# A change to a kernel

A Trainium2 kernel in raw Bass. Each change is traced through the code before it is run; then its result is given, and at the end why.

## The inputs

From the reference program:

~~~python
kernel_name = 'mk_metaformer_d1_conv_nchw256_r2_0886f8'
~~~

The reference program's inputs, by name, type and shape:

~~~text
x: float32 [16, 128, 32, 32]
L0_conv_w_qkv: float32 [768, 128]
L0_conv_w_out: float32 [128, 256]
L0_conv_b_out: float32 [128]
L0_ffn_Wr: float32 [128, 8]
L0_ffn_br: float32 [8]
L0_ffn_W1: float32 [8, 128, 128]
L0_ffn_b1: float32 [8, 128]
L0_ffn_g1: float32 [8, 128]
L0_ffn_be1: float32 [8, 128]
L0_ffn_m1: float32 [8, 128]
L0_ffn_v1: float32 [8, 128]
L0_ffn_W2: float32 [8, 128, 128]
L0_ffn_b2: float32 [8, 128]
L0_ffn_g2: float32 [8, 128]
L0_ffn_be2: float32 [8, 128]
L0_ffn_m2: float32 [8, 128]
L0_ffn_v2: float32 [8, 128]
L0_ffn_Wo: float32 [8, 128, 128]
L0_ffn_bo: float32 [8, 128]
~~~

## The kernel

This version passes the check below. Parts that the changes do not touch are left out, as marked.

~~~python
from contextlib import ExitStack
import numpy as np
import concourse.bass as bass
from concourse import mybir
F32 = mybir.dt.float32
F32R = mybir.dt.float32r
ALU = mybir.AluOpType
ACT = mybir.ActivationFunctionType
AX = mybir.AxisListType
IMAGES, C, SIDE = 16, 128, 32
PIXELS = SIDE * SIDE
CHUNKS = PIXELS // 128
# ... lines 13 to 20 left out
CONSTANTS = {MINUS_HALF: -0.5, BN_EPS_K: BN_EPS, ONE_C: 1.0 / C, MINUS_ONE: -1.0}
TWO_MEAN, DIFFERENCE, SQUARES, BETWEEN, MINUS_MEAN, WITHIN, VARIANCE = range(7)
SHIFT, RSTD = range(2)
OF_X, OF_X1 = slice(0, 1), slice(1, 2)
def wait(engine, semaphore, count):
    if not isinstance(count, int) or count > 0:
        engine.wait_ge(semaphore, count)
def at(t, n):
    return isinstance(t, int) and t == n
def metaformer_kernel(nc, x, w_qkv, w_out, b_out, Wr, br, W1, W2, Wo, small, bo, ident_in, heads_in, out):
# ... lines 31 to 36 left out
    LAST_PIECES = [slice(0, BANK), slice(BANK, BANK + 256), slice(BANK + 256, PIXELS)]
    MIDDLE = 6
    CONSTANTS_SET = 8 + len(CONSTANTS)
    x1_dram = nc.dram_tensor("x1_scratch", [IMAGES, C, PIXELS], F32, kind="Internal").ap()
    rows_dram = nc.dram_tensor("rows_scratch", [IMAGES + 4, 1, 3 * PIXELS], F32, kind="Internal").ap()
    route_dram = nc.dram_tensor("route_scratch", [EXPERTS, PIXELS], F32, kind="Internal").ap()
    with ExitStack() as ctx:
# ... lines 44 to 56 left out
        bo_sb = sb("bo_sb", [EXPERTS, C])
        bo_full = sb("bo_full", [EXPERTS, C])
        wr_sb = sb("wr_sb", [C, EXPERTS])
        br_sb = sb("br_sb", [128, EXPERTS])
        feat = sb("feat", [128, CHUNKS, C])
# ... lines 62 to 65 left out
        wqkv_sb = sb("wqkv_sb", [128, 6, C])
        wout_sb = sb("wout_sb", [C, LATENT])
        bout_sb = sb("bout_sb", [C, 1])
        wkT_hi = sb("wkT_hi", [C, LATENT], F32R)
        wkT_lo = sb("wkT_lo", [C, LATENT], F32R)
# ... lines 71 to 76 left out
        xT = sb("xT", [128, CHUNKS, C])
        x1T = sb("x1T", [128, CHUNKS, C])
# ... lines 79 to 82 left out
        x_res = [sb(f"x_res{p}", [C, PIXELS]) for p in range(2)]
        sb("spacer", [128, 56])
        xn_hi = [sb(f"xn_hi{p}", [C, PIXELS], F32R) for p in range(2)]
        xn_lo = [sb(f"xn_lo{p}", [C, PIXELS], F32R) for p in range(2)]
# ... lines 87 to 92 left out
        gT = sb("gT", [C, LATENT])
        y_sb = sb("y_sb", [128, 2, C])
        mT_hi = sb("mT_hi", [C, C], F32R)
        mT_lo = sb("mT_lo", [C, C], F32R)
        xn2T = sb("xn2T", [128, CHUNKS, C])
# ... lines 98 to 100 left out
        st = sb("st", [128, 2, CHUNKS, 6])
        terms = sb("terms", [128, 7, 2, CHUNKS])
        norms = sb("norms", [128, 4, 2, 2, CHUNKS])
        p_tok, p_chan, p_k, p_e, p_g = banks(0, 2), banks(2, 2), banks(4, 2), banks(6, 1), banks(7, 1)
        k_out = [p_k, p_tok]
        p_late = banks(6, 2)
# ... lines 107 to 110 left out
        r0_spread, r_loaded, x_scaled = sem("r0_spread"), sem("r_loaded"), sem("x_scaled")
# ... lines 112 to 114 left out
        in_loaded = [sem(f"in_loaded{r}") for r in range(4)]
# ... lines 116 to 122 left out
        mean_done, wk_centred, w_centred, wout_spread = sem("mean_done"), sem("wk_centred"), sem("w_centred"), sem("wout_spread")
# ... lines 124 to 126 left out
        k_done, tx_done, y_done = sem("k_done"), sem("tx_done"), sem("y_done")
# ... lines 128 to 131 left out
        copy1_done, copy2_done = sem("copy1_done"), sem("copy2_done")
        g_moved, max_done, negmax_done = sem("g_moved"), sem("max_done"), sem("negmax_done")
        rsum_done, y_moved, stats1_done, m_lo_done = sem("rsum_done"), sem("y_moved"), sem("stats1_done"), sem("m_lo_done")
        x1_done, xn_lo_done, stats2_done, norm2_first = sem("x1_done"), sem("xn_lo_done"), sem("stats2_done"), sem("norm2_first")
        stats_done = [stats1_done, stats2_done]
        sums_done, terms_done, var_done = sem("sums_done"), sem("terms_done"), sem("var_done")
        rstd_done, ln_done = sem("rstd_done"), sem("ln_done")
        norm2_middle = sem("norm2_middle")
        norm2_last, feat_done = sem("norm2_last"), sem("feat_done")
        def rounds(engine, step):
            def valid(t):
                return dict(s=t + 3 < IMAGES, n=t + 2 < IMAGES, a=t + 1 < IMAGES, c=t >= 1, f=t >= 2, d=t >= 3)
            for t in range(4):
                step(t, t, **valid(t))
            with engine.Fori(0, 2) as i:
                for t in range(4, 8):
# ... lines 148 to 154 stand in the diff
            return 4 * u - 4 * r + 16
        def stored_count(index, q):
            return 8 * index - 8 * q + 16
        featT = xT[:].rearrange("p n c -> p (n c)")
        logits = sb("logits", [128, CHUNKS, EXPERTS])
        top = sb("top", [128, CHUNKS])
        shifted = sb("shifted", [128, CHUNKS, EXPERTS])
        grown = sb("grown", [128, CHUNKS, EXPERTS])
        total = sb("total", [128, CHUNKS])
        share = sb("share", [128, CHUNKS])
        route = sb("route", [128, EXPERTS, CHUNKS])
        routeT = sb("routeT", [EXPERTS, PIXELS])
        route_rows = heads[0:EXPERTS * CHUNKS, :]
        bias_out = x1T[:].rearrange("p n c -> p (n c)")
        sb("spacer_experts", [128, 104])
        xs_in = [sb(f"xs_in{p}", [C, PIXELS]) for p in range(2)]
        xs_hi = [sb(f"xs_hi{p}", [C, PIXELS], F32R) for p in range(2)]
        xs_lo = [sb(f"xs_lo{p}", [C, PIXELS], F32R) for p in range(2)]
# ... lines 173 to 176 left out
        feat_most = sb("feat_most", [C, PIXELS])
# ... lines 178 to 180 left out
        x_in = [route_all[:, 6], route_all[:, 7], z2_early[0], z2_early[1]]
        x_tokens = [xT[:], as_tokens(4), xs_in[1][:].rearrange("p (n c) -> p n c", c=C), as_tokens(5)]
        x1_tokens = [x1T[:], w_raw[:, 2]]
        def rstd_rows(t):
            return xs_in[0][:] if isinstance(t, int) and t < 4 else w_raw[:, 0].rearrange("p e h -> p (e h)")
# ... lines 186 to 215 left out
        def exists(s):
            return not isinstance(s, int) or 0 <= s < SLOTS
        block = ctx.enter_context(nc.Block())
        @block.sync
        def _(sp):
            sp.dma_start(ident[:], ident_in).then_inc(ident_loaded, 16)
            sp.dma_start(x_in[0][:, 0:BANK], x[0][:, 0:BANK]).then_inc(x0_loaded, 16)
            sp.dma_start(x_in[0][:, BANK:PIXELS], x[0][:, BANK:PIXELS]).then_inc(in_loaded[0], 16)
# ... lines 224 to 228 left out
            sp.dma_start(x_in[1], x[1]).then_inc(in_loaded[1], 16)
# ... lines 230 to 234 left out
            for u in (2, 3):
                sp.dma_start(x_in[u], x[u]).then_inc(in_loaded[u], 16)
            def load_rows(b):
                sp.wait_ge(xs_made, b)
                sp.dma_start(rows[:].rearrange("p (k c) -> p k c", k=2),
                             rows_dram[b + 4].rearrange("o (k c) -> o k c", k=3)[:, 0:3:2, :].to_broadcast([128, 2, PIXELS])
                             ).then_inc(rows_loaded, 16)
            def store_rows(index, q):
                sp.wait_ge(rows_moved, index + 1)
                sp.dma_start(rows_dram[index].rearrange("o (r c) -> (o r) c", c=128), rows_out[q][:]).then_inc(rows_stored[q], 16)
            def step(t, r, s, n, a, c, f, d):
                p = r % 2
                q = 1 - p
                store_rows(t, p)
                if a:
                    sp.wait_ge(rows_stored[p], stored_count(t, p))
                    wait(sp, x_scaled, t)
                    if at(t, 0):
                        sp.wait_ge(by_head_done, 2)
                    if not isinstance(t, int):
                        sp.wait_ge(w_split, 2)
                    sp.dma_start(rstd_rows(t), rows_dram[t, 0:1, PIXELS:2 * PIXELS].to_broadcast([128, PIXELS])).then_inc(r_loaded, 16)
                if not isinstance(t, int) or t >= 2:
# ... lines 258 to 265 stand in the diff
                    load_rows(0)
                    sp.dma_start(xs_in[0][:], x1_dram[0]).then_inc(xs_loaded[0], 16)
                if at(t, IMAGES - 1):
                    sp.wait_ge(rows_stored[1], stored_count(5, 1))
                    sp.wait_ge(x1_stored[1], 16)
                    sp.wait_ge(g_done, IMAGES - 1)
                    sp.dma_start(xs_in[1][:], x1_dram[1]).then_inc(xs_loaded[1], 16)
                if not isinstance(t, int) or t >= 2:
                    sp.wait_ge(x1t_done, t - 1)
                sp.dma_start(x_res[p][:], x[t]).then_inc(res_loaded[p], 16)
                if c:
                    sp.wait_ge(x1_done, t)
                    sp.dma_start(x1_dram[t - 1], x_res[q][:]).then_inc(x1_stored[q], 16)
                if at(t, IMAGES - 2):
                    load_rows(1)
            rounds(sp, step)
# ... lines 282 to 306 left out
            with sp.Fori(0, IMAGES // 2 - 1) as i:
                for p in range(2):
                    load(2 * i + (2 + p), p)
            sp.wait_ge(out_done, IMAGES - 1)
            sp.dma_start(out[IMAGES - 2], x_res[0][:]).then_inc(out_stored[0], 16)
            sp.wait_ge(out_stored[0], 16 * (IMAGES // 2))
            for n, px in enumerate(LAST_PIECES):
                sp.wait_ge(last_done, n + 1)
                sp.dma_start(out[IMAGES - 1][:, px], x_res[1][:, px]).then_inc(out_stored[n % 2], 16)
            sp.wait_ge(out_stored[0], 16 * (IMAGES // 2 + 2))
            sp.wait_ge(out_stored[1], 16 * (IMAGES // 2))
        @block.tensor
        def _(pe):
            def step(t, r, s, n, a, c, f, d):
                p = r % 2
                q = 1 - p
# ... lines 323 to 330 stand in the diff
                    pe.wait_ge(by_head_moved, 1)
                    turn_rows(-1, 3, p_e)
                    turn_x(2, 2, 1)
                if at(t, 1):
                    pe.wait_ge(w1_shifted, 1)
                    pe.wait_ge(cols_done, 1)
                    spread_scales(p_chan, S2)
                if c:
                    pe.wait_ge(g_moved, t)
                    heads_out()
                if f:
                    pe.wait_ge(x1_done, t - 1)
                    turn(p_chan, lambda n: x_res[p][:, 128 * n:128 * (n + 1)]).then_inc(x1t_done, 1)
                if s and not at(t, 0):
                    turn_x(t + 3, (r + 3) % 4, 2 * t + 1)
                if at(t, IMAGES - 1):
                    pe.wait_ge(exp_done, 2 * t + 1)
                    pe.wait_ge(xs_lo_done, 1)
                    half_layer1(p_k, 0, 0)
                if c:
                    pe.wait_ge(y_moved, t)
# ... lines 352 to 356 left out
                if at(t, IMAGES - 1):
                    half_layer1(p_k, 0, 1).then_inc(l1_done, 1)
                if c:
                    pe.wait_ge(m_lo_done, t)
                    wait(pe, copy2_done, t - 1)
# ... lines 362 to 374 left out
            def turn_x(u, k, exponentials):
                pe.wait_ge(in_loaded[k], in_count(u, k))
                pe.wait_ge(exp_done, exponentials)
                pe.wait_ge(copy1_done, u)
                turn(p_k, lambda n: x_in[k][:, 128 * n:128 * (n + 1)]).then_inc(tx_done, 1)
            def product_by_head(j):
                pe.wait_ge(w_centred, 1)
                pe.wait_ge(wout_spread, j + 1)
                pe.matmul((p_e, p_g)[j], wqkv_sb[:, 4 + j, :], wout_by_head[:, j].rearrange("p h c -> p (h c)"),
                          start=True, stop=True).then_inc(by_head_done, 1)
# ... lines 385 to 391 left out
            def add_m(q):
                for n in range(2):
                    px = slice(BANK * n, BANK * (n + 1))
# ... lines 395 to 398 left out
            def turn_rows(t, k, bank):
                pe.wait_ge(ln_done, t + 3)
                wait(pe, rows_moved, t + 1)
# ... lines 402 to 405 left out
            def keep_running(count):
                for _ in range(count):
                    pe.matmul(p_late[:, 0:128], minus_mean[:], minus_mean[:], start=True, stop=True)
# ... lines 409 to 418 left out
                mm.then_inc(shift_done, 1)
            def shifts_through_wo():
                pe.wait_ge(t2_ready, 1)
                pe.wait_ge(by_head_moved, 2)
                for e in range(EXPERTS):
                    mm = pe.matmul(p_g[0:EXPERTS, 256:384], t2_diag[:].rearrange("p e f -> p (e f)")[:, 8 * e:8 * (e + 1)],
                                   w_raw[:, 2, e, :], start=e == 0, stop=e == EXPERTS - 1)
                mm.then_inc(wo_t2_done, 1)
            def turn(dst, chunk):
                return turn_part(dst, 128, chunk)
            def turn_part(dst, rows, chunk, first=0, last=CHUNKS):
                for n in range(first, last):
                    mm = pe.transpose(dst[0:rows, 128 * n:128 * (n + 1)], chunk(n), ident[:])
                return mm
            def k_half(t, p, j):
                half = slice(128 * j, 128 * (j + 1))
# ... lines 435 to 441 stand in the diff
                        pe.wait_ge(copy1_done, min(t + 3, IMAGES) if isinstance(t, int) else t + 3)
                for n in range(2):
                    px = slice(BANK * n, BANK * (n + 1))
                    if at(t, 0) and (j, n) == (0, 1):
                        pe.wait_ge(xn_lo_done, 1)
                    for w, xs in ((wkT_hi, xn_hi), (wkT_lo, xn_hi), (wkT_hi, xn_lo)):
                        mm = pe.matmul(k_out[j][:, px], w[:, half], xs[p][:, px],
                                       start=w is wkT_hi and xs is xn_hi, stop=xs is xn_lo)
                    mm.then_inc(k_done, 1)
            def turn_e(t, i):
                if i == 0:
                    pe.wait_ge(exp_done, 2 * t + 2)
                    pe.wait_ge(rows_moved, t + 1)
                if i == 3:
                    pe.wait_ge(e_moved, 4 * t + 1)
                for n in range(2):
# ... lines 458 to 462 left out
            def add_g(t, r, i):
# ... lines 464 to 466 left out
                for n in range(2):
                    chunk = 2 * i + n
                    mm = pe.matmul(p_g[:, 0:LATENT], x_tokens[r][:, chunk, :], ekT[:, chunk, :],
# ... lines 470 to 472 left out
            def layer(dst, which, e, hi, lo, first, last):
                for w, part in ((w_hi, hi), (w_lo, hi), (w_hi, lo)):
                    for n in range(2):
                        px = slice(BANK * n, BANK * (n + 1))
# ... lines 477 to 479 left out
            def half_layer1(dst, s, n):
                px = slice(BANK * n, BANK * (n + 1))
# ... lines 482 to 485 left out
            def half_layer2(n):
                px = slice(BANK * n, BANK * (n + 1))
# ... lines 488 to 493 left out
            def layer1(s, k, image):
# ... lines 495 to 497 left out
                wait(pe, h1_lo_done, s - 1)
                layer(z1[k % 2], 0, e, xs_hi[p], xs_lo[p], True, True).then_inc(l1_done, 1)
            def layer2(s, k):
                pe.wait_ge(h1_lo_done, s + 1)
                if isinstance(s, int) and s <= EARLY:
                    wait(pe, z2_moved, s)
# ... lines 504 to 509 left out
            def layer3(s, k, image):
# ... lines 511 to 513 left out
                if isinstance(s, int) and s == L3_LAG:
# ... lines 515 to 517 left out
                if isinstance(s, int) and s == SLOTS - 1 + L3_LAG:
                    for n in range(2):
                        px = slice(BANK * n, BANK * (n + 1))
# ... lines 521 to 525 left out
                else:
                    layer(y, 2, e, h2_hi[r], h2_lo[r], e == 0, e == EXPERTS - 1).then_inc(l3_done, 1)
            pe.wait_ge(const_set, 1)
            keep_running(6)
            pe.wait_ge(ident_loaded, 16)
            pe.wait_ge(x0_loaded, 16)
            turn_part(p_k, 128, lambda n: x_in[0][:, 128 * n:128 * (n + 1)], 0, 4).then_inc(x0_turned, 1)
            pe.wait_ge(in_loaded[0], 16)
            turn_part(p_k, 128, lambda n: x_in[0][:, 128 * n:128 * (n + 1)], 4, CHUNKS).then_inc(tx_done, 1)
            keep_running(5)
            pe.wait_ge(attn_w, 4 * 16)
            for j in range(2):
                mm = pe.transpose(p_chan[:, BANK + 128 * j:BANK + 128 * (j + 1)],
                                  wout_sb[:, 128 * j:128 * (j + 1)], ident[:])
            mm.then_inc(wT_done, 1)
            pe.wait_ge(wk_centred, 1)
# ... lines 542 to 555 stand in the diff
            pe.wait_ge(g_moved, IMAGES)
            heads_out()
            pe.wait_ge(x1_done, IMAGES - 1)
            half_layer1(p_k, 1, 0)
            half_layer1(p_k, 1, 1).then_inc(l1_done, 1)
            pe.wait_ge(y_moved, IMAGES)
            turn_rows(IMAGES, 0, p_g)
            for j in range(2):
                mm = pe.matmul(p_g[:, 256:384], wqkv_sb[:, j, :], y_sb[:, j, :], start=j == 0, stop=j == 1)
            mm.then_inc(m_done, 1)
            pe.wait_ge(copy2_done, IMAGES - 1)
            half_layer2(0)
            pe.wait_ge(m_lo_done, IMAGES)
            add_m(1)
            half_layer2(1).then_inc(l2_done, 1)
            pe.wait_ge(x1_done, IMAGES)
            turn(p_late, lambda n: x_res[1][:, 128 * n:128 * (n + 1)]).then_inc(x1t_done, 1)
# ... lines 573 to 576 left out
            layer1_into(p_k, 2)
            pe.wait_ge(feat_done, IMAGES - 1)
            turn(p_chan, lambda n: feat[:, n, :]).then_inc(turned, 1)
            pe.wait_ge(rows_moved, IMAGES + 3)
            layer1_into(p_late, 3)
            layer2(2, 2)
            pe.wait_ge(feat_most_moved, 1)
            pe.wait_ge(norm2_first, IMAGES - SHARED)
            pe.wait_ge(norm2_middle, 1)
            pe.wait_ge(norm2_last, IMAGES)
            turn(p_chan, lambda n: xn2T[:, n, :]).then_inc(last_turned, 1)
            pe.wait_ge(h1_lo_done, 3)
            layer1_into(p_k, 4)
            pe.wait_ge(h1_lo_done, 4)
            pe.wait_ge(feat_moved, 1)
            for n in range(CHUNKS):
                mm = pe.matmul(p_late[:, EXPERTS * n:EXPERTS * (n + 1)], featT[:, 128 * n:128 * (n + 1)], wr_sb[:], start=True, stop=True)
# ... lines 594 to 599 left out
            turn(p_late, lambda n: route[:, 0, n:n + 1].to_broadcast([128, 128])).then_inc(spread, 1)
            pe.wait_ge(h1_lo_done, 5)
            turn(p_k, lambda n: route[:, 1, n:n + 1].to_broadcast([128, 128])).then_inc(spread, 1)
            pe.wait_ge(z2_moved, EARLY)
            turn(p_tok, lambda n: route[:, 2, n:n + 1].to_broadcast([128, 128])).then_inc(spread, 1)
# ... lines 605 to 611 left out
            layer1_into(p_late, 5)
# ... lines 613 to 627 left out
        def _(act):
            def expert_weights_high(k):
                nc.scalar.copy(w_hi[:, k].rearrange("p e h -> p (e h)"),
                               w_raw[:, k].rearrange("p e h -> p (e h)")).then_inc(w_hi_done, 1)
            def step(t, r, s, n, a, c, f, d):
                p = r % 2
                q = 1 - p
                if c:
                    act.wait_ge(g_done, t)
                    wait(act, y_done, t - 1)
                    nc.scalar.copy(gT[:], p_g[:, 0:LATENT]).then_inc(g_moved, 1)
# ... lines 639 to 643 left out
                if at(t, 0):
                    move_by_head(1)
                    copy_x(2, 2)
                if f:
                    act.wait_ge(x1t_done, t - 1)
                    wait(act, norm2_last, t - 3)
                    if at(t, 3):
                        act.wait_ge(w_split, 1)
                    nc.scalar.copy(x1_tokens[p], p_chan.rearrange("p (n c) -> p n c", c=C)).then_inc(copy2_done, 1)
                if c:
                    act.wait_ge(m_done, t)
                    wait(act, mx_done, t - 1)
                    nc.scalar.copy(mT_hi[:], p_g[:, 256:384]).then_inc(m_hi_done, 1)
                move_e(t, r, 0)
                move_e(t, r, 1)
                if s and not at(t, 0):
                    copy_x(t + 3, (r + 3) % 4)
                if at(t, IMAGES - 2):
                    first_xs_high(0)
                if at(t, IMAGES - 1):
                    h1_high(0, 0, p_k)
                    norm2_high(t - 3, q)
                if a and not at(t, 0):
                    high_part(t, (r + 1) % 4, q)
# ... lines 668 to 675 stand in the diff
                    act.wait_ge(w1_shifted, 1)
                    expert_weights_high(0)
# ... lines 678 to 688 stand in the diff
                nc.scalar.copy(xn_hi[q][:], x_in[k]).then_inc(xn_hi_done, 1)
            def norm2_high(image, q):
                act.wait_ge(ln_done, image + 6)
                act.wait_ge(feat_done, image)
                k = (image + 3) % 4
                for n in range(norm2_split(image)):
                    ins = nc.scalar.activation(xn2T[:, n, :], x1_tokens[q][:, n, :], ACT.Identity,
                                               bias=norms[:, k, SHIFT, 1, n:n + 1], scale=norms[:, k, RSTD, 1, n:n + 1])
                ins.then_inc(norm2_first, 1)
            def move_by_head(j):
                act.wait_ge(by_head_done, j + 1)
                nc.scalar.copy(by_head[:, j], (p_e, p_g)[j]).then_inc(by_head_moved, 1)
            def spread_wout(j):
                act.wait_ge(wT_done, 1)
                for h in range(4):
                    ins = nc.scalar.activation(wout_by_head[:, j, h], p_chan[:, BANK + 128 * j:BANK + 128 * (j + 1)], ACT.Identity,
                                               scale=heads[:, HEAD_DIM * h:HEAD_DIM * h + 1])
                ins.then_inc(wout_spread, 1)
            def move_rows(index, q, bank):
                act.wait_ge(rows_turned, index + 1)
                if not isinstance(index, int) or index >= 2:
# ... lines 710 to 712 left out
            def first_xs_high(b):
                act.wait_ge(xs_made, b + 1)
                nc.scalar.copy(xs_hi[b][:], xs_in[b][:]).then_inc(xs_hi_done, 1)
            def move_e(t, r, i):
                act.wait_ge(e_done, 4 * t + i + 1)
                if i == 0:
                    act.wait_ge(ln_done, t + 1)
                    wait(act, g_done, t)
# ... lines 721 to 725 left out
            def exp_half(t, p, j):
                act.wait_ge(negmax_done, 2 * t + j + 1)
                if j == 0:
                    wait(act, e_done, 4 * t)
                if j == 0:
                    wait(act, rsum_done, t - 1)
                nc.scalar.activation(ek[j], k_out[j], ACT.Exp, bias=negmax[:, j:j + 1],
                                     accum_out=sums[p][:, j:j + 1]).then_inc(exp_done, 1)
            def h1_high(s, k, src=None):
                r = k % 2
                act.wait_ge(l1_done, s + 1)
                wait(act, l2_done, s - 1)
                nc.scalar.activation(h1_hi[r][:], z1[r] if src is None else src, ACT.Relu).then_inc(h1_hi_done, 1)
            def z2_out(s):
                act.wait_ge(l2_done, s + 1)
                nc.scalar.copy(z2_early[s], z2).then_inc(z2_moved, 1)
            def keep_spread(e, src):
                act.wait_ge(spread, e + 1)
                if e < 2:
                    act.wait_ge(h2w_done, e + 1)
                nc.scalar.copy(route_all[:, e, :], src).then_inc(spread_moved[e], 1)
            def h2_high(s, k):
                r = k % RING
                act.wait_ge(h2w_done, s + 2 if at(s, EARLY - 1) else s + 1)
                wait(act, l3_done, s - RING + 1)
                nc.scalar.copy(h2_hi[r][:], h2w[r]).then_inc(h2_hi_done, 1)
            act.wait_ge(x0_turned, 1)
            nc.scalar.copy(x_tokens[0][:, 0:4, :], p_k[:, 0:BANK].rearrange("p (n c) -> p n c", c=C)).then_inc(x0_copied, 1)
            act.wait_ge(tx_done, 1)
            nc.scalar.copy(x_tokens[0][:, 4:CHUNKS, :], p_k[:, BANK:PIXELS].rearrange("p (n c) -> p n c", c=C)).then_inc(copy1_done, 1)
# ... lines 756 to 766 stand in the diff
            act.wait_ge(g_done, IMAGES)
            act.wait_ge(y_done, IMAGES - 1)
            nc.scalar.copy(gT[:], p_g[:, 0:LATENT]).then_inc(g_moved, 1)
            move_rows(IMAGES, 0, p_e)
            act.wait_ge(x1t_done, IMAGES - 1)
            act.wait_ge(norm2_first, IMAGES - 3 - SHARED)
            act.wait_ge(norm2_last, IMAGES - 3)
            nc.scalar.copy(x1T[:], p_tok).then_inc(copy2_done, 1)
            act.wait_ge(m_done, IMAGES)
            move_rows(IMAGES + 1, 1, p_g)
            act.wait_ge(mx_done, IMAGES - 1)
            nc.scalar.copy(mT_hi[:], p_g[:, 256:384]).then_inc(m_hi_done, 1)
            h1_high(1, 1, p_k)
            z2_out(0)
            act.wait_ge(x1t_done, IMAGES)
            nc.scalar.copy(xT[:], p_late).then_inc(copy2_done, 1)
# ... lines 783 to 801 left out
            nc.scalar.copy(route_rows, p_chan[0:EXPERTS * CHUNKS, 0:128]).then_inc(routeT_moved, 1)
# ... lines 803 to 805 left out
            keep_spread(0, p_late)
            h2_high(1, 1)
            keep_spread(1, p_k)
            act.wait_ge(bias_done, 1)
            nc.scalar.copy(bias_out, y).then_inc(bias_moved, 1)
# ... lines 811 to 814 left out
            def slot(s, k, image):
# ... lines 816 to 819 left out
                if k % EXPERTS == 4 and exists(s + EXPERTS):
                    p = 1 - k // EXPERTS
                    act.wait_ge(xs_made, image + 2)
                    wait(act, l1_done, s - 4)
                    nc.scalar.copy(xs_hi[p][:], xs_in[p][:]).then_inc(xs_hi_done, 1)
            slots(act, slot)
        @block.vector
        def _(dve):
            flat = [w_raw[:, k].rearrange("p e h -> p (e h)") for k in range(3)]
            def step(t, r, s, n, a, c, f, d):
                p = r % 2
                q = 1 - p
                for j in range(2):
                    head_max(t, j)
                if c:
                    dve.wait_ge(exp_done, 2 * t)
                    nc.vector.reciprocal(rsum[:], sums[q][:]).then_inc(rsum_done, 1)
                    dve.wait_ge(rsum_done, t)
                    dve.wait_ge(y_done, t)
                    wait(dve, m_done, t - 1)
                    for j in range(2):
# ... lines 841 to 852 stand in the diff
                    dve.wait_ge(shift_done, 1)
                    dve.wait_ge(scaled, 1)
                    nc.vector.tensor_tensor(flat[0], flat[0], p_chan, ALU.add).then_inc(w1_shifted, 1)
# ... lines 856 to 861 stand in the diff
                    dve.wait_ge(mx_done, t)
                    dve.wait_ge(res_loaded[q], 8 * t + (0 if q else 8))
                    nc.vector.scalar_tensor_tensor(out=x_res[q][:], in0=p_chan, scalar=bout_sb[:, 0:1], in1=x_res[q][:],
                                                   op0=ALU.add, op1=ALU.add).then_inc(x1_done, 1)
                if a:
                    dve.wait_ge(xn_hi_done, t + 2)
                    nc.vector.tensor_tensor(xn_lo[q][:], x_in[(r + 1) % 4], xn_hi[q][:].bitcast(F32), ALU.subtract).then_inc(xn_lo_done, 1)
                if s:
                    halves(0, x_tokens[(r + 3) % 4], t + 3)
                if at(t, IMAGES - 1):
                    h1_low(0, 0, p_k)
                    statistics(IMAGES, OF_X1)
                    norm2_part(IMAGES - 3, x1_tokens[1])
            def scale_first(half):
                px = slice(BANK * half, BANK * (half + 1))
                dve.wait_ge(r0_spread, half + 1)
                nc.vector.tensor_tensor(x_in[0][:, px], x_in[0][:, px], p_tok[:, px], ALU.mult).then_inc(x0_scaled, 1)
            def centre(k, n, order):
                nc.vector.tensor_reduce(w_mean[:, k:k + n], wqkv_sb[:, k:k + n, :], AX.X, ALU.add).then_inc(mean_done, 1)
                dve.wait_ge(mean_done, 2 * order + 1)
                nc.vector.tensor_scalar(w_mean[:, k:k + n], w_mean[:, k:k + n], 1.0 / C, None, ALU.mult).then_inc(mean_done, 1)
                dve.wait_ge(mean_done, 2 * order + 2)
                return nc.vector.tensor_tensor(wqkv_sb[:, k:k + n, :], wqkv_sb[:, k:k + n, :],
                                               w_mean[:, k:k + n].unsqueeze(2).to_broadcast([128, n, C]), ALU.subtract)
            def scale_weights(k):
                dve.wait_ge(expert_w, 6 * 16)
                dve.wait_ge(bcast_done, k + 1)
                nc.vector.tensor_tensor(flat[k], flat[k], p_chan, ALU.mult).then_inc(scaled, 1)
            def halves(k, tokens, image):
                halves_part(k, tokens, image, 0, CHUNKS).then_inc(stats_done[k], 1)
            def halves_part(k, tokens, image, first, last):
                dve.wait_ge((copy1_done, copy2_done)[k], image + 1)
# ... lines 894 to 904 left out
            def statistics(t, ks):
                h, o = st[:, ks], terms[:, :, ks]
                if ks.start == 0:
                    dve.wait_ge(stats_done[0], t + 3)
                if ks.stop == 2:
                    dve.wait_ge(stats_done[1], t - 2)
                wait(dve, ln_done, t + 2)
                nc.vector.tensor_tensor(o[:, TWO_MEAN], h[:, :, :, 1], h[:, :, :, 4], ALU.add)
                nc.vector.tensor_tensor(o[:, DIFFERENCE], h[:, :, :, 1], h[:, :, :, 4], ALU.subtract)
                nc.vector.tensor_tensor(o[:, SQUARES], h[:, :, :, 2], h[:, :, :, 5], ALU.add).then_inc(sums_done, 1)
                dve.wait_ge(sums_done, t + 3)
                nc.vector.scalar_tensor_tensor(out=o[:, BETWEEN], in0=o[:, DIFFERENCE], scalar=0.25, in1=o[:, DIFFERENCE],
                                               op0=ALU.mult, op1=ALU.mult)
                nc.vector.tensor_scalar(o[:, MINUS_MEAN], o[:, TWO_MEAN], -0.5, None, ALU.mult)
                nc.vector.scalar_tensor_tensor(out=o[:, WITHIN], in0=o[:, SQUARES], scalar=1.0 / C, in1=eps[:, ks],
                                               op0=ALU.mult, op1=ALU.add).then_inc(terms_done, 1)
                dve.wait_ge(terms_done, t + 3)
                nc.vector.tensor_tensor(o[:, VARIANCE], o[:, WITHIN], o[:, BETWEEN], ALU.add).then_inc(var_done, 1)
            def head_max(t, j):
# ... lines 924 to 927 left out
                wait(dve, exp_done, 2 * t + j - 1)
                nc.vector.tensor_scalar(negmax[:, j:j + 1], rawmax[:, j, 0:1], rawmax[:, j, 1:2], -1.0,
                                        ALU.max, ALU.mult).then_inc(negmax_done, 1)
            def h1_low(s, k, src=None):
                r = k % 2
                dve.wait_ge(h1_hi_done, s + 1)
                nc.vector.scalar_tensor_tensor(out=h1_lo[r][:], in0=z1[r] if src is None else src, scalar=0.0, in1=h1_hi[r][:].bitcast(F32),
                                               op0=ALU.max, op1=ALU.subtract).then_inc(h1_lo_done, 1)
            def weigh(s, k):
                e = k % EXPERTS
                z, weights = z2, route_all[:, e, :]
                if isinstance(s, int) and s < EARLY:
# ... lines 940 to 945 left out
                if at(s, 0) or at(s, 1):
                    dve.wait_ge(spread, s + 1)
                    weights = (p_late, p_k)[s]
                elif isinstance(s, int) and s < EXPERTS:
                    dve.wait_ge(*((spread_moved[s], 1) if s < SPREAD else (route_loaded[s], 16)))
                wait(dve, h2_hi_done, s - RING + 1)
                wait(dve, h2_lo_done, s - RING + 1)
# ... lines 953 to 960 left out
            for n in range(4):
                nc.vector.bn_stats(st[:, 0, n, :], x_tokens[0][:, n, :])
            dve.wait_ge(copy1_done, 1)
            for n in range(4, CHUNKS):
                ins = nc.vector.bn_stats(st[:, 0, n, :], x_tokens[0][:, n, :])
            ins.then_inc(stats_done[0], 1)
            statistics(-2, OF_X)
            dve.wait_ge(attn_w, 4 * 16)
            centre(2, 2, 0).then_inc(wk_centred, 1)
            dve.wait_ge(wk_hi_done, 1)
            nc.vector.tensor_tensor(wkT_lo[:], p_chan[:, 0:LATENT], wkT_hi[:].bitcast(F32), ALU.subtract).then_inc(wk_moved, 1)
            centre(4, 2, 1).then_inc(w_centred, 1)
            scale_first(0)
            scale_first(1)
            dve.wait_ge(xn0_hi_done, 1)
            nc.vector.tensor_tensor(xn_lo[0][:, 0:BANK], x_in[0][:, 0:BANK], xn_hi[0][:, 0:BANK].bitcast(F32),
                                    ALU.subtract).then_inc(xn0_lo_done, 1)
            dve.wait_ge(xn_hi_done, 1)
            nc.vector.tensor_tensor(xn_lo[0][:, BANK:PIXELS], x_in[0][:, BANK:PIXELS], xn_hi[0][:, BANK:PIXELS].bitcast(F32),
# ... lines 980 to 986 stand in the diff
            dve.wait_ge(rsum_done, IMAGES)
            dve.wait_ge(y_done, IMAGES)
            dve.wait_ge(m_done, IMAGES - 1)
            for j in range(2):
                ins = nc.vector.tensor_scalar(y_sb[:, j, :], p_g[:, 128 * j:128 * (j + 1)], rsum[:, j:j + 1], None, ALU.mult)
            ins.then_inc(y_moved, 1)
            halves_part(1, x1T, IMAGES - 2, 0, CHUNKS).then_inc(stats_done[1], 1)
            dve.wait_ge(m_hi_done, IMAGES)
            nc.vector.tensor_tensor(mT_lo[:], p_g[:, 256:384], mT_hi[:].bitcast(F32), ALU.subtract).then_inc(m_lo_done, 1)
            statistics(IMAGES + 1, OF_X1)
            dve.wait_ge(mx_done, IMAGES)
            dve.wait_ge(res_loaded[1], 8 * IMAGES)
            nc.vector.scalar_tensor_tensor(out=x_res[1][:], in0=p_chan, scalar=bout_sb[:, 0:1], in1=x_res[1][:],
                                           op0=ALU.add, op1=ALU.add).then_inc(x1_done, 1)
            h1_low(1, 1, p_k)
            norm2_part(IMAGES - 2, x1T)
            halves(1, xT, IMAGES - 1)
            statistics(IMAGES + 2, OF_X1)
# ... lines 1005 to 1012 left out
            nc.vector.tensor_tensor(logits[:], p_late[:, 0:CHUNKS * EXPERTS].rearrange("p (n e) -> p n e", e=EXPERTS),
# ... lines 1014 to 1043 left out
            for n in range(2):
                px = slice(BANK * n, BANK * (n + 1))
# ... lines 1046 to 1052 left out
        def _(pool):
# ... lines 1054 to 1089 left out
            def statistics(t, k, ks):
                pool.wait_ge(var_done, t + 3)
                wait(pool, rows_turned, t - 2)
                wait(pool, e_moved, min(4 * t - 4, 4 * IMAGES) if isinstance(t, int) else 4 * t - 4)
                ins = nc.gpsimd.tensor_tensor(norms[:, k, RSTD, ks], terms[:, VARIANCE, ks],
                                              const[:, MINUS_HALF].rearrange("p (k n) -> p k n", k=2)[:, ks], ALU.pow)
                if ks.stop == 1:
                    ins.then_inc(ln_done, 1)
                else:
                    ins.then_inc(rstd_done, 1)
                    pool.wait_ge(rstd_done, t - 2)
                    nc.gpsimd.tensor_tensor(norms[:, k, SHIFT, 1], terms[:, MINUS_MEAN, 1], norms[:, k, RSTD, 1],
                                            ALU.mult).then_inc(ln_done, 1)
            def norm2(image, k, src, chunks):
                pool.wait_ge(ln_done, image + 6)
                wait(pool, feat_done, image)
                nc.gpsimd.tensor_tensor(ln_wait[:], const[:, ONE_C, 0:CHUNKS], const[:, ONE_C, 0:CHUNKS], ALU.add)
                for n in chunks:
                    ins = nc.gpsimd.tensor_scalar(xn2T[:, n, :], src[:, n, :], norms[:, k, RSTD, 1, n:n + 1],
                                                  norms[:, k, SHIFT, 1, n:n + 1], ALU.mult, ALU.add)
                ins.then_inc(norm2_last, 1)
            def scale_x(t, k):
                pool.wait_ge(r_loaded, 16 * t + 16)
                pool.wait_ge(tx_done, t + 2)
                nc.gpsimd.tensor_tensor(x_in[k], x_in[k], rstd_rows(t), ALU.mult).then_inc(x_scaled, 1)
            def scale_xs(b, p):
                pool.wait_ge(xs_loaded[p], 8 * b + (8 if p else 16))
                pool.wait_ge(rows_loaded, 16 * b + 16)
                nc.gpsimd.tensor_tensor(xs_in[p][:], xs_in[p][:], rows[:, PIXELS:], ALU.mult).then_inc(xs_scaled, 1)
            def shift_xs(b, p):
                pool.wait_ge(xs_scaled, b + 1)
                nc.gpsimd.tensor_tensor(xs_in[p][:], xs_in[p][:], rows[:, 0:PIXELS], ALU.add).then_inc(xs_made, 1)
            def low_part(k, count):
                pool.wait_ge(w_hi_done, count)
                nc.gpsimd.tensor_tensor(w_lo[:, k].rearrange("p e h -> p (e h)"), w_raw[:, k].rearrange("p e h -> p (e h)"),
                                        w_hi[:, k].rearrange("p e h -> p (e h)").bitcast(F32), ALU.subtract).then_inc(w_split, 1)
            def split_low(b, p):
                pool.wait_ge(xs_hi_done, b + 1)
                nc.gpsimd.tensor_tensor(xs_lo[p][:], xs_in[p][:], xs_hi[p][:].bitcast(F32), ALU.subtract).then_inc(xs_lo_done, 1)
            def h2_low(s, k):
                r = k % RING
                pool.wait_ge(h2_hi_done, s + 1)
# ... lines 1132 to 1156 stand in the diff
            def add_feature(image):
                if norm2_split(image):
                    pool.wait_ge(norm2_first, image + 1 - SHARED)
                pool.wait_ge(norm2_last, image + 1)
                wait(pool, feat_done, image)
                nc.gpsimd.tensor_tensor(feat[:], feat[:], xn2T[:], ALU.add).then_inc(feat_done, 1)
            statistics(-2, 2, OF_X)
            second_layer()
            statistics(-1, 3, OF_X)
            rounds(pool, step)
            def bias_x1(b, p):
                pool.wait_ge(x1_loaded[p], 8 * b + (8 if p else 16))
                nc.gpsimd.tensor_tensor(x_res[p][:], x_res[p][:], bias_out, ALU.add).then_inc(x1_biased, 1)
            add_feature(IMAGES - 3)
            scale_xs(1, 1)
            for image, tokens in ((IMAGES - 2, x1T), (IMAGES - 1, xT)):
                statistics(image + 3, (image + 3) % 4, OF_X1)
# ... lines 1174 to 1176 left out
            shift_xs(1, 1)
            pool.wait_ge(route_done, 1)
            split_low(1, 1)
# ... lines 1180 to 1184 left out
            def slot(s, k, image):
                if exists(s - 2) and not at(s, SLOTS + 1):
                    h2_low(s - 2, k - 2)
                if k % EXPERTS == 1 and exists(s + EXPERTS):
                    scale_xs(image + 1, 1 - k // EXPERTS)
                if k % EXPERTS == 3 and exists(s + EXPERTS):
                    shift_xs(image + 1, 1 - k // EXPERTS)
                if k % EXPERTS == 5 and exists(s + EXPERTS):
                    split_low(image + 1, 1 - k // EXPERTS)
# ... lines 1194 to 1198 left out
def kernel(x, L0_conv_w_qkv, L0_conv_w_out, L0_conv_b_out, L0_ffn_Wr, L0_ffn_br, L0_ffn_W1, L0_ffn_b1, L0_ffn_g1,
# ... lines 1200 to 1206 left out
    arrays = {
        "x": np.asarray(x).reshape(IMAGES, C, PIXELS),
        "w_qkv": np.asarray(L0_conv_w_qkv),
        "w_out": np.asarray(L0_conv_w_out),
        "b_out": np.asarray(L0_conv_b_out).reshape(C, 1),
# ... lines 1212 to 1224 left out
    out = nc.dram_tensor("out_0", [IMAGES, C, PIXELS], F32, kind="ExternalOutput").ap()
    metaformer_kernel(nc, *args, out)
    result = run(nc, [arrays], core_ids=[0]).results[0]["out_0"]
    return result.reshape(IMAGES, C, SIDE, SIDE)
~~~

## The check

Each version is built for the chip and then run in the instruction-level simulator with its race detector on. The run must end, and the outputs must be finite and agree with the reference within bounds. A version can fail by a data race, a semaphore race, a deadlock, NaN or inf, wrong values, a read of memory that it has not written, or a refusal by the build. The simulator fills memory that was never written with NaN and refuses most reads of bytes that still belong to an earlier tile.

## Change 1, to the kernel above

~~~diff
--- before.py
+++ after.py
@@ -148,7 +148,7 @@
                     step(4 * i + t, t % 4, **valid(t))
             for t in range(IMAGES - 4, IMAGES):
                 step(t, t % 4, **valid(t))
-        SHARED = IMAGES - 5
+        SHARED = IMAGES - 7
         def norm2_split(image):
             return 4 if isinstance(image, int) and image >= SHARED else 0
         def in_count(u, r):
@@ -258,8 +258,9 @@
                     sp.wait_ge(x1_stored[p], 8 * t - 8 * p)
                 if not isinstance(t, int) or t + 4 < IMAGES:
                     sp.wait_ge(xn_lo_done, t + 1)
+                    wait(sp, y_moved, t)
                     sp.dma_start(x_in[r], x[t + 4]).then_inc(in_loaded[r], 16)
-                if at(t, IMAGES - 3):
+                if at(t, IMAGES - 4):
                     sp.wait_ge(rows_stored[0], stored_count(4, 0))
                     sp.wait_ge(x1_stored[0], 16)
                     sp.wait_ge(by_head_done, 2)
@@ -323,8 +324,9 @@
                 k_half(t, p, 0)
                 k_half(t, p, 1)
                 if at(t, 0):
+                    pe.wait_ge(copy1_done, 2)
+                    product_by_head(0)
                     product_by_head(1)
-                    pe.wait_ge(wout_spread, 2)
                     pe.wait_ge(wk_moved, 1)
                     pe.wait_ge(first_cols_done, 1)
                     spread_scales(p_chan, S1)
@@ -435,7 +437,7 @@
                 if j == 0:
                     if at(t, 0):
                         pe.wait_ge(xn0_lo_done, 1)
-                        pe.wait_ge(copy1_done, 2)
+                        pe.wait_ge(copy1_done, 1)
                         pe.wait_ge(wk_moved, 1)
                     else:
                         pe.wait_ge(xn_lo_done, t + 1)
@@ -542,14 +544,12 @@
             for k in range(2):
                 mm = pe.transpose(p_chan[:, 128 * k:128 * (k + 1)], wqkv_sb[:, 2 + k, :], ident[:])
             mm.then_inc(wkT_done, 1)
-            pe.wait_ge(in_loaded[1], 16)
-            pe.wait_ge(copy1_done, 1)
-            turn(p_k, lambda n: x_in[1][:, 128 * n:128 * (n + 1)]).then_inc(tx_done, 1)
             pe.wait_ge(ln_done, 1)
             for first in (0, 4):
                 turn_part(p_tok, 128, lambda n: norms[:, 2, RSTD, 0, n:n + 1].to_broadcast([128, 128]),
                           first, first + 4).then_inc(r0_spread, 1)
-            product_by_head(0)
+            pe.wait_ge(in_loaded[1], 16)
+            turn(p_late, lambda n: x_in[1][:, 128 * n:128 * (n + 1)]).then_inc(tx_done, 1)
             rounds(pe, step)
             pe.wait_ge(h1_lo_done, 1)
             turn(p_tok, lambda n: x_res[0][:, 128 * n:128 * (n + 1)]).then_inc(x1t_done, 1)
@@ -668,8 +668,8 @@
                 move_e(t, r, 2)
                 move_e(t, r, 3)
                 if at(t, 0):
+                    high_part(t, (r + 1) % 4, q)
                     copy_x(3, 3)
-                    high_part(t, (r + 1) % 4, q)
                     act.wait_ge(expert_w, 6 * 16)
                     expert_weights_high(2)
                 if at(t, 1):
@@ -678,11 +678,11 @@
                 if at(t, 2):
                     act.wait_ge(scaled, 2)
                     expert_weights_high(1)
-                if at(t, IMAGES - 2):
+                if isinstance(t, int) and SHARED <= t - 3 < IMAGES - 4:
                     norm2_high(t - 3, q)
-            def copy_x(u, k):
+            def copy_x(u, k, src=p_k):
                 act.wait_ge(tx_done, u + 1)
-                nc.scalar.copy(x_tokens[k], p_k.rearrange("p (n c) -> p n c", c=C)).then_inc(copy1_done, 1)
+                nc.scalar.copy(x_tokens[k], src.rearrange("p (n c) -> p n c", c=C)).then_inc(copy1_done, 1)
             def high_part(t, k, q):
                 act.wait_ge(x_scaled, t + 1)
                 wait(act, mx_done, t)
@@ -756,11 +756,11 @@
             spread_wout(0)
             act.wait_ge(wkT_done, 1)
             nc.scalar.copy(wkT_hi[:], p_chan[:, 0:LATENT]).then_inc(wk_hi_done, 1)
-            copy_x(1, 1)
             act.wait_ge(x0_scaled, 1)
             nc.scalar.copy(xn_hi[0][:, 0:BANK], x_in[0][:, 0:BANK]).then_inc(xn0_hi_done, 1)
             act.wait_ge(x0_scaled, 2)
             nc.scalar.copy(xn_hi[0][:, BANK:PIXELS], x_in[0][:, BANK:PIXELS]).then_inc(xn_hi_done, 1)
+            copy_x(1, 1, p_late)
             spread_wout(1)
             move_by_head(0)
             rounds(act, step)
@@ -841,12 +841,13 @@
                         ins = nc.vector.tensor_scalar(y_sb[:, j, :], p_g[:, 128 * j:128 * (j + 1)], rsum[:, j:j + 1], None, ALU.mult)
                     ins.then_inc(y_moved, 1)
                 if at(t, 0):
+                    centre(0, 2, 2)
                     scale_weights(0)
                     halves(0, x_tokens[2], 2)
                 if at(t, 1):
                     scale_weights(1)
-                if n or d:
-                    statistics(t, slice(0 if n else 1, 2 if d else 1))
+                if n:
+                    statistics(t, slice(0, 2 if d else 1))
                 if at(t, 0):
                     dve.wait_ge(wo_t2_done, 1)
                     nc.vector.tensor_tensor(bo_full[:], p_g[0:EXPERTS, 256:384], bo_sb[:], ALU.add).then_inc(bo_full_done, 1)
@@ -856,6 +857,8 @@
                 if c:
                     dve.wait_ge(m_hi_done, t)
                     nc.vector.tensor_tensor(mT_lo[:], p_g[:, 256:384], mT_hi[:].bitcast(F32), ALU.subtract).then_inc(m_lo_done, 1)
+                if not n:
+                    statistics(t, OF_X1)
                 if f:
                     halves(1, x1_tokens[p], t - 2)
                 if c:
@@ -980,7 +983,6 @@
                                     ALU.subtract).then_inc(xn_lo_done, 1)
             halves(0, x_tokens[1], 1)
             statistics(-1, OF_X)
-            centre(0, 2, 2)
             rounds(dve, step)
             dve.wait_ge(exp_done, 2 * IMAGES)
             nc.vector.reciprocal(rsum[:], sums[1][:]).then_inc(rsum_done, 1)
@@ -1132,25 +1134,27 @@
                 nc.gpsimd.tensor_tensor(h2_lo[r][:], h2w[r], h2_hi[r][:].bitcast(F32), ALU.subtract).then_inc(h2_lo_done, 1)
             def step(t, r, s, n, a, c, f, d):
                 q = 1 - r % 2
-                if at(t, IMAGES - 2):
-                    shift_xs(0, 0)
-                if a:
-                    scale_x(t, (r + 1) % 4)
-                if n or d:
-                    statistics(t, r, slice(0 if n else 1, 2 if d else 1))
-                if at(t, IMAGES - 2):
-                    split_low(0, 0)
                 if at(t, 1):
                     low_part(2, 1)
                 if at(t, 2):
                     low_part(0, 2)
                 if at(t, 3):
                     low_part(1, 3)
+                if n:
+                    pool.wait_ge(var_done, t + 3)
+                if a:
+                    scale_x(t, (r + 1) % 4)
+                if n or d:
+                    statistics(t, r, slice(0 if n else 1, 2 if d else 1))
+                if at(t, IMAGES - 4):
+                    scale_xs(0, 0)
+                if at(t, IMAGES - 3):
+                    shift_xs(0, 0)
+                if at(t, IMAGES - 2):
+                    split_low(0, 0)
                 if d:
                     norm2(t - 3, r, x1_tokens[q], range(norm2_split(t - 3), CHUNKS))
                     add_feature(t - 3)
-                if at(t, IMAGES - 3):
-                    scale_xs(0, 0)
                 if at(t, IMAGES - 1):
                     statistics(IMAGES, 0, OF_X1)
                     norm2(IMAGES - 3, 0, x1_tokens[1], range(norm2_split(IMAGES - 3), CHUNKS))
~~~

### Trace

**Step 1, hunks in order.**
- SHARED goes from 11 to 9, which moves `norm2_split`, the `norm2_first` counts and the `add_feature` wait.
- sync: a new `wait(sp, y_moved, t)` before the `x_in[r]` reload. The `load_rows(0)` and `xs_in[0]` block moves from t=13 to t=12.
- tensor, step 0: waits `copy1_done` 2, then both by-head products (banks 6, 7). The explicit `wout_spread` 2 wait goes.
- tensor, `k_half` at t=0: `copy1_done` 2 becomes 1.
- tensor prologue: image 1 is transposed into `p_late` (banks 6, 7) after `r0_spread`, no longer into `p_k`. `product_by_head(0)` leaves.
- scalar: `high_part(0)` goes before `copy_x(3,3)`. `norm2_high` runs at t=12, 13, 14. `copy_x` gains `src`. `copy_x(1,1,p_late)` moves later.
- vector: `centre(0,2,2)` moves into step 0. `statistics` for t=14, 15 moves behind `m_lo`.
- gpsimd: `low_part` comes first, a `var_done` wait precedes `scale_x`, and `scale_xs`/`shift_xs`/`split_low` are at t=12/13/14.

**Step 2, SHARED counts.** `norm2_high` runs under `SHARED <= t - 3 < IMAGES - 4`, so for images 9, 10, 11, and `at(t, IMAGES - 1)` adds image 12. That gives four increments, and scalar's `norm2_first >= IMAGES - 3 - SHARED` is 4. `add_feature(9)` waits 9+1-9 = 1 and `add_feature(10)` waits 2. The loop ends at t=11 and 12..15 are Python ints, so image 9 at t=12 is an int on both engines. gpsimd's `range(4, 8)` meets scalar's chunks 0..3 exactly. The final `norm2_first >= IMAGES - SHARED` is 7, images 9..15. The call for 15 is in left-out lines; the old total of 5 fits images 11..15 in the same way.

**Step 3, what the earlier norm2_high reads.** At t=12, r=0, q=1: it reads `x1_tokens[1]`, written at t=11 (p=1, image 9). It is overwritten at t=13 by scalar, after `norm2_last >= 10` and after `x1t_done` 12, whose turn on the tensor engine follows `g_moved` 13, a scalar increment later than the read. It reads `norms[:, 0]` after `ln_done` 15, which is statistics(12). Could `statistics(IMAGES, 0, OF_X1)` overwrite that row early? gpsimd reaches it only after `add_feature(9)` has waited on `norm2_first` 1. `xn2T[0:4]` is rewritten only after `feat_done >= image`. No hazard.

**Step 4, p_late for image 1.** Earlier writes there are `keep_running`, on the same engine. Scalar reads it in `copy_x(1, 1, p_late)` after `tx_done` 2. The next writers in banks 6 and 7 are `product_by_head(0)` and `(1)`, behind `copy1_done` 2. `p_late` has 1024 columns, eight 128-wide transposes. Default `src=p_k` is bound in the enclosing scope. The `tx_done` order is still image 0, 1, 2, so `scale_x(0)`'s `tx_done >= 2` still means image 1.

**Step 5, k_half at t=0.** `p_k` now held only image 0, whose last reader gives `copy1_done` 1, so 1 suffices. The half j=1 writes `p_tok`, read by `scale_first`. `xn0_lo_done`, and `xn_lo_done` 1 before (0,1), follow `xn_hi_done`, which follows `x0_scaled` 2. Covered.

**Step 6, the removed wout_spread wait.** `spread_scales(p_chan, S1)` overwrites what `spread_wout(1)` reads. `product_by_head(1)` itself waits `pe.wait_ge(wout_spread, j + 1)`, which is 2, just before. The order survives.

**Step 7, prologue cycle?** Scalar runs the copies, `copy_x(1)`, `spread_wout(1)`, then `move_by_head(0)`, which waits for a product now inside PE step 0. That product needs `k_half(0)` (vector's `xn_lo_done` 1, scalar's earlier copies), `copy1_done` 2 and `wout_spread` 1. All precede `move_by_head(0)` on scalar. Vector's `halves(0, x_tokens[1], 1)` needs `copy1_done` 2, which needs the PE transpose after `r0_spread` and `ln_done` 1. No loop.

**Step 8, gpsimd's new var_done wait.** At t=0 `scale_x(0)` waits `var_done` 3, that is vector's statistics(0). That needs `stats_done[0]` 3 from `halves(0, x_tokens[2], 2)`, which needs `copy1_done` 3, scalar's `copy_x(2,2)`. This stands before `high_part(0)`, the one that blocks on `x_scaled` 1. It also needs `scale_weights(0)` with `bcast_done` 1, from PE step 0, whose waits up to there lie on prologue work. `copy_x(3,3)` is needed by none of them. In a middle trip t=6, statistics(6) needs image 8's halves (vector step 5), `ln_done` 8 and `stats_done[1]` 4; it precedes vector's own `xn_hi_done` wait. `scale_x(6)` feeds only what follows. For t=13, `n` still holds; t=14 skips it.

**Step 9, low_part first.** Step 1 waits `w_hi_done` 1 (end of scalar step 0), step 2 waits 2 (end of step 1, after `w1_shifted` from vector step 0), step 3 waits 3 (end of step 2, `scaled` 2). Scalar step t needs `x_scaled` t+1 from gpsimd step t, never from step t+1. The `w_split` order is unchanged.

**Step 10, statistics behind m_lo at t=14, 15.** Could `m_done` depend on `ln_done` t+3? `turn_rows(t)` waits for that, and its step call is in left-out lines. The indices help: `turn_rows(-1)` makes row 0, `turn_rows(t)` row t+1, and `turn_e(t, 0)` already waits `rows_moved` t+1, the row of statistics t-1. `move_rows(IMAGES, 0, p_e)` in the tail takes row 16 from bank 6, which `turn_e` occupies, so the call for t fits after the E turns, later than m. The printed lines show no cycle, but the call itself is unseen. `statistics` still precedes `halves(1, ...)`, so `st[:, 1]` is read before rewriting.

**Step 11, sync's y_moved.** At step t it wants vector's y of step t, for image t-1. That hangs on `heads_out`, `g_moved` t and `head_max(t)`. Loads later in this sync step serve `x1` of step t+1 and image t+4. A later line already waits `x1t_done` t-1. No cycle.

**Step 12, xs at t=12.** `stored_count(4, 0)` = 48: rows 0, 2, 4, long done. `rstd_rows(12)` is `w_raw[:, 0]`, and `scale_x(3)`, the last user of `xs_in[0]` as row buffer, precedes `x_scaled` 12. gpsimd's `scale_xs(0,0)` at t=12 waits for loads depending on scalar's row 12 and `x_scaled` 12 only. `load_rows(1)` still waits `xs_made` 1, now from t=13. `split_low` waits scalar's `first_xs_high(0)` in the same step 14. The allocation of `rows` is not printed.

**Step 13, centre(0,2,2).** Its last write to `wqkv_sb[:, 0:2]` carries no increment. Its printed reader is the m product, behind `y_moved`, incremented by a later vector instruction in step 1. The `mean_done` counts 5 and 6 still come third.

**Step 14, weighing.** Every moved access found a closing wait. The riskiest is `p_late` for image 1, closed by `pe.wait_ge(copy1_done, 2)` before the products. Residual doubt is a hang through the unseen `turn_rows` call, or an alias of `rows` at t=12. The forecast is a pass.

Verdict before the run: it passes the check (chance of passing: 82 in 100).

### Result

The version passed the check.

## Why change 1 passed

A near version failed with a data race:

~~~text
RaceCondition: Single-core race (core 0)
READ(st) without proper synchronization with prior op WRITE(st) which is DVE instruction #528, but this READ is only synchronized with DVE instructions through #527.
Prior Instruction I-4647 : DVE BNStats wait:S[copy2_done]>=13 out=[dt.float32@st_set+48:[[96, 128], [1, 6]]] in=[dt.float32@x1T_set:[[1024, 128], [1, 128]]] 
Current Instruction I-4662 : DVE TensorTensor wait:S[ln_done]>=16 out=[dt.float32@terms_set+8:[[112, 128], [1, 8]]] in=[dt.float32@st_set+49:[[96, 128], [6, 8]], dt.float32@st_set+52:[[96, 128], [6, 8]]] op=AluOpType.add 
~~~

From that version to this one:

~~~diff
--- before.py
+++ after.py
@@ -255,9 +255,9 @@
                         sp.wait_ge(w_split, 2)
                     sp.dma_start(rstd_rows(t), rows_dram[t, 0:1, PIXELS:2 * PIXELS].to_broadcast([128, PIXELS])).then_inc(r_loaded, 16)
-                    sp.wait_ge(r_loaded, 16 * t + 16)
                 if not isinstance(t, int) or t >= 2:
                     sp.wait_ge(x1_stored[p], 8 * t - 8 * p)
                 if not isinstance(t, int) or t + 4 < IMAGES:
                     sp.wait_ge(xn_lo_done, t + 1)
+                    wait(sp, y_moved, t)
                     sp.dma_start(x_in[r], x[t + 4]).then_inc(in_loaded[r], 16)
                 if at(t, IMAGES - 4):
@@ -858,5 +858,5 @@
                     dve.wait_ge(m_hi_done, t)
                     nc.vector.tensor_tensor(mT_lo[:], p_g[:, 256:384], mT_hi[:].bitcast(F32), ALU.subtract).then_inc(m_lo_done, 1)
-                if at(t, IMAGES - 1):
+                if not n:
                     statistics(t, OF_X1)
                 if f:
@@ -872,6 +872,4 @@
                 if s:
                     halves(0, x_tokens[(r + 3) % 4], t + 3)
-                if at(t, IMAGES - 2):
-                    statistics(t, OF_X1)
                 if at(t, IMAGES - 1):
                     h1_low(0, 0, p_k)
@@ -1137,6 +1135,4 @@
             def step(t, r, s, n, a, c, f, d):
                 q = 1 - r % 2
-                if at(t, IMAGES - 2):
-                    shift_xs(0, 0)
                 if at(t, 1):
                     low_part(2, 1)
@@ -1149,10 +1145,12 @@
                 if a:
                     scale_x(t, (r + 1) % 4)
+                if n or d:
+                    statistics(t, r, slice(0 if n else 1, 2 if d else 1))
+                if at(t, IMAGES - 4):
+                    scale_xs(0, 0)
+                if at(t, IMAGES - 3):
+                    shift_xs(0, 0)
                 if at(t, IMAGES - 2):
                     split_low(0, 0)
-                if n or d:
-                    statistics(t, r, slice(0 if n else 1, 2 if d else 1))
-                if at(t, IMAGES - 3):
-                    scale_xs(0, 0)
                 if d:
                     norm2(t - 3, r, x1_tokens[q], range(norm2_split(t - 3), CHUNKS))
~~~

The easiest place to break is vector step 14, where `st[:, 1]` is read for image 11 and then refilled for image 12. Here `if not n:` runs `statistics(t, OF_X1)` before `halves(1, x1_tokens[p], t - 2)`. Its wait `stats_done[1]` >= t - 2 is 12, the count completed by image 11's `halves` in step 13. Step 15 repeats this with 13, for image 12, before image 13's `halves`.

The near version had the t=14 call after `halves`, under `if at(t, IMAGES - 2):`. Its message fits exactly. The write waits `copy2_done` >= 13, which is `image + 1` for image 12. The read waits `ln_done` >= 16, which is t + 2 for t=14. The read still asks only for count 12, while the newest writes of `st` belong to count 13, so nothing orders it after instruction I-4647.

The rule, from the Trainium skill's VectorE page and the message: queue order does not make a same-engine read-after-write safe. On a chip the moved read could also have taken image 12's statistics, or a mixture, for image 11 (not run).

The trace in hindsight. The deciding step is 10: "`statistics` still precedes `halves(1, ...)`, so `st[:, 1]` is read before rewriting". It gives no counts; they are 12 at t=14 and 13 at t=15.

Step 5 is false in "`xn0_lo_done`, and `xn_lo_done` 1 before (0,1), follow `xn_hi_done`". Only `xn_lo_done` does: `xn0_lo_done` follows `xn0_hi_done`, which waits `x0_scaled` 1. The order still holds, because `p_tok`'s second half is written only after the (0,1) wait.

Step 12 is too narrow in "depending on scalar's row 12 and `x_scaled` 12 only". Before those loads the sync queue also waits `sp.wait_ge(x1_stored[p], 8 * t - 8 * p)`, which is 96 at t=12: the store of x1 of image 10, from step 11. That is earlier work, so the conclusion stands.

Step 14 ranks `p_late` riskiest, while the near version broke at `st`. Step 10 rested on an unseen `turn_rows` call, and step 12 left the allocation of `rows` open. The simulator pass shows no hang and no reported race there.

To carry over. When a statistics read is moved within a software-pipelined step, recount its wait against the buffer's refill in the same step: a count that fits before the refill is one too low after it, even on one engine.
